# A change to a kernel

A Trainium2 kernel in raw Bass. Each change is traced through the code before it is run; then its result is given, and at the end why.

## The inputs

From the reference program:

~~~python
kernel_name = 'mk_adaln_d1_jaxref_r8_f70f1d'
~~~

The reference program's inputs, by name, type and shape:

~~~text
L0_attn_q: float32 [16, 256, 128]
L0_attn_Wq: float32 [128, 128]
L0_attn_bq: float32 [128]
L0_attn_Wk: float32 [128, 128]
L0_attn_bk: float32 [128]
L0_attn_Wv: float32 [128, 128]
L0_attn_bv: float32 [128]
L0_attn_Wo: float32 [128, 128]
L0_attn_bo: float32 [128]
L0_attn_rel_table: float32 [129, 8]
L0_ffn_rw1: float32 [128, 512]
L0_ffn_rb1: float32 [512]
L0_ffn_rw2: float32 [512, 8]
L0_ffn_rb2: float32 [8]
L0_ffn_w1: float32 [8, 128, 512]
L0_ffn_b1: float32 [8, 512]
L0_ffn_w2: float32 [8, 512, 128]
L0_ffn_b2: float32 [8, 128]
L0_c: float32 [16, 128]
L0_wmod: float32 [128, 768]
~~~

## The kernel

This version passes the check below. Parts that the changes do not touch are left out, as marked.

~~~python
import concourse.bass as bass
from concourse import mybir
from contextlib import ExitStack
B, S, E = 16, 256, 128
H, D = 16, 8
REL = 64
HID, EXP = 512, 8
EPS = 1e-5
TT = B * S // 128
JB = S // 128
FP = mybir.dt.float32
FR = mybir.dt.float32r
U32 = mybir.dt.uint32
ALU = mybir.AluOpType
ACT = mybir.ActivationFunctionType
AX = mybir.AxisListType
def rep(ap, axis, n):
    shape = list(ap.shape)
    shape.insert(axis, n)
    return ap.unsqueeze(axis).broadcast_to(shape)
HG = H // 4
PAIRS = H // 2
STEPS = B * PAIRS
AHEAD = 6
SLOTS = 8
STAGES = 4
RINGS = 4
RW = 3 * REL
PITCH = 320
BASES = (2 * REL - 1, 0)
COLS = (0, S - RW)
FIRST = slice(0, 4)
REST = slice(4, TT)
LATE = B - 2
SENDS = {b: (b - 5,) for b in range(5, B - 1)}
SENDS[B - 1] = B - 6, B - 5
START = 7
M_SLOTS = ((("q23", 1),), (("k01", 1),), (("k23", 1),), (("logits", -3), ("v", 1)),
           (("y", -1), ("nh", 2)), (("u01", -2),), (("u23", -2),), (("q01", 2),))
X_SLOTS = ((), (("rank", -4),), (("turn", -2),), (("tally", 1 - B),), (("rows", -3),), (("back", -2),), (("t", -1),), ())
W_SLOTS = ((2, (1,)), (3, (0,)), (3, (1,)), None, (0, (0, 1)), (1, (0,)), (1, (1,)), (2, (0,)))
# ... lines 42 to 48 stand in the diff
M_FULL, X_FULL, M_TAKEN, X_TAKEN = {}, {}, {}, {}
def list_jobs(of, done, slots, last, filled, taken):
    full = dve = act = 0
    for b in range(B):
        for p in range(PAIRS):
            jobs = [(name, b + shift) for name, shift in slots[p]
                    if 0 <= b + shift < B and (name != "rank" or (b + shift) % 2)
                    and (name != "tally" or b == B - 1)]
            done[b, p] = full, dve, act
            if jobs:
                of[b, p] = jobs
                full += 1
                by_act = sum(name in BY_ACT for name, _ in jobs)
                act += by_act
                dve += len(jobs) - by_act
                filled.update({job: full for job in jobs})
                taken.update({job: (dve, act) for job in jobs})
    done["end"] = full, dve, act
    for job in last:
        full += 1
        act += int(job[0] in BY_ACT)
        dve += int(job[0] not in BY_ACT)
        filled[job], taken[job] = full, (dve, act)
list_jobs(M_OF, M_DONE, M_SLOTS, M_LAST, M_FULL, M_TAKEN)
list_jobs(X_OF, X_DONE, X_SLOTS, X_LAST, X_FULL, X_TAKEN)
def so_far(done, b, p):
    n = PAIRS * b + p + 1
    at = n // PAIRS, n % PAIRS
    return done[at] if at in done else done["end"]
CT = 512
CHUNKS = B * S // CT
CK = CT // 128
EARLY = slice(0, 2 * CK)
LATER = slice(2 * CK, TT)
HK = HID // 128
TOKENS = B * S
ET = 384
EK = ET // 128
MOST = -(-TOKENS // ET)
AREA = TOKENS + ET
ROW = E + 1
JOBS = (2 * TOKENS + EXP * (ET - 1)) // ET
UNUSED = EXP * AREA
KNOWN = 12
FULL = -(-(2 * S * KNOWN - EXP * (ET - 1)) // ET)
HELD = 10
# ... lines 95 to 101 stand in the diff
    x_v = q.rearrange("b (n p) e -> p (b n) e", p=128)
    out_v = out.rearrange("b (n p) e -> p (b n) e", p=128)
    with ExitStack() as ctx:
        def sb(name, shape, dt=FP):
            return ctx.enter_context(nc.sbuf_tensor(name, shape, dt))
        X = sb("X", [128, TT, E])
        ident = sb("ident", [128, 128])
        modT = sb("modT", [128, 6, B])
        mv = sb("mv", [128, TT, 2])
        rstd = sb("rstd", [128, TT])
        rw1_s = sb("rw1_s", [128, HID])
        rw2_s = sb("rw2_s", [128, HK, 128])
        rb1T = sb("rb1T", [128, HK])
        rb2T = sb("rb2T", [128, 1])
        b1T = sb("b1T", [128, EXP, HK])
        b2T = sb("b2T", [128, EXP])
        rows = sb("rows", [128, 2, RINGS, 2, ROW])
        slot_u = sb("slot_u", [128, 2, TT], U32)
        earlier = sb("earlier", [128, TT + 1, EXP])
        ones = sb("ones", [128, 128])
        p2 = sb("p2", [128, TT])
        firstrow = sb("firstrow", [128, JOBS], U32)
        expert = sb("expert", [128, JOBS], U32)
        fill = sb("fill", [128, EK, ROW])
        slots_d = nc.dram_tensor("slots_d", (UNUSED + ET, ROW), FP, kind="Internal").ap()
        filled = ctx.enter_context(nc.semaphore("filled"))
        sent = [ctx.enter_context(nc.semaphore(f"sent{k}")) for k in range(RINGS)]
        ahead = [(rw1_s[:], rw1),
                 (rw2_s[:, :, 0:EXP], rw2.rearrange("(k p) e -> p k e", p=128)),
                 (rb1T[:], rb1.rearrange("(k p) -> p k", p=128)),
                 (rb2T[0:EXP, :], rb2.rearrange("(e a) -> e a", a=1)),
                 (b1T[:], b1.rearrange("x (k p) -> p x k", p=128)),
                 (b2T[:], b2.rearrange("x p -> p x"))]
        pairs_d = nc.dram_tensor("pairs_d", (EXP, 2, 128, 2, HID), FP, kind="Internal").ap()
        block = ctx.enter_context(nc.Block(no_gpsimd_drain=True))
        def sm(name):
            return ctx.enter_context(nc.semaphore(name))
        planned = sm("planned")
        attention(nc, block, sm, planned, x_v, X, ident, modT, mv, rstd, Wq, bq, Wk, bk, Wv, bv, Wo, bo, rel, c, wmod,
                  ahead, rw1_s, rb1T, rw2_s, rb2T, w1, w2, pairs_d, rows, slot_u, earlier, ones,
                  slots_d, sent, p2, firstrow, expert, fill, filled, b1T, b2T, out_v)
def past(engine, semaphore, count):
    if not isinstance(count, int) or count > 0:
        engine.wait_ge(semaphore, count)
def shifted(b, p, n):
    return b + (p + n) // PAIRS, (p + n) % PAIRS
def before(b, p):
    return shifted(b, p, -1)
def attention(nc, block, sm, planned, x_v, X, ident, modT, mv, rstd, Wq, bq, Wk, bk, Wv, bv, Wo, bo, rel, c, wmod,
              ahead, rw1_s, rb1T, rw2_s, rb2T, w1, w2, pairs_d, rows, slot_u, earlier, ones,
              slots_d, sent, p2, firstrow, expert, fill, filled, b1T, b2T, out_v):
    ctx = ExitStack()
    with ctx:
# ... lines 155 to 184 left out
        stats = t("stats", [128, TT, 6])
        tmp = t("tmp", [128, TT])
# ... lines 187 to 210 left out
        logit = t("logit", [128, TT, EXP])
# ... lines 212 to 215 left out
        chosen = t("chosen", [128, 2, TT, EXP])
# ... lines 217 to 219 left out
        vals = t("vals", [128, 2, TT, EXP])
        v12 = t("v12", [128, 2, TT])
        token = t("token", [128, 2, TT])
# ... lines 223 to 225 left out
        total = t("total", [128, EXP])
# ... lines 227 to 257 left out
        y1 = t("y1", [128, TT, E])
        y2 = t("y2", [128, TT, E])
# ... lines 260 to 268 left out
        p1 = t("p1", [128, TT])
# ... lines 270 to 305 left out
        halved, squashed, measured, norm2_done, mix_done, mix_late, choice, slot_link, slotted, moved = (
            sm("halved"), sm("squashed"), sm("measured"), sm("norm2_done"), sm("mix_done"),
            sm("mix_late"), sm("choice"), sm("slot_link"), sm("slotted"), sm("moved"))
        consts_done, totalled, counted, table = sm("consts_done"), sm("totalled"), sm("counted"), sm("table")
# ... lines 310 to 451 left out
        def _(pool):
# ... lines 453 to 465 left out
            def stack(b, par, i):
# ... lines 467 to 472 left out
                pool.tensor_tensor(dst[:, par, at, :], xqk[:, i, :, :], part[:].bitcast(FP), ALU.subtract)\
                    .then_inc(stack_done, 1)
            def normalise(b):
                at = slice(2 * b, 2 * b + 2)
                then(pool.tensor_tensor(nrm[:], X[:, at, :], mv[:, at, 0:1].broadcast_to([128, 2, E]), ALU.subtract))
                pool.tensor_tensor(nrm[:], nrm[:], rep(rstd[:, at], 2, E), ALU.mult).then_inc(nrm_done, 1)
            def split_piece(n):
# ... lines 480 to 483 left out
                pool.tensor_tensor(pair[:, 1, :], raw[:], pair[:, 0, :].bitcast(FP), ALU.subtract)\
# ... lines 485 to 499 left out
            pool.iota(earlier[:, 0, :], [[AREA // 128, EXP]], base=0, channel_multiplier=0,
# ... lines 501 to 518 left out
            def normalise_again(r):
                at = slice(2 * r, 2 * r + 2)
                pool.wait_ge(measured, 2 * r + 2)
                past(pool, x_full, X_FULL["turn", r - 1] if r > 0 else 0)
                then(pool.tensor_scalar(var2[:], mv2[:, :, 1], EPS, None, ALU.add))
                then(pool.tensor_tensor(rstd2[:], var2[:], power[:], ALU.pow))
                then(pool.tensor_tensor(tmp2[:], rstd2[:], rstd2[:], ALU.mult))
                then(pool.tensor_tensor(tmp2[:], tmp2[:], var2[:], ALU.mult))
                then(pool.tensor_scalar(tmp2[:], tmp2[:], -0.5, 1.5, ALU.mult, ALU.add))
                then(pool.tensor_tensor(rstd2[:], rstd2[:], tmp2[:], ALU.mult))
                then(pool.tensor_tensor(n2[:], X[:, at, :], mv2[:, :, 0:1].broadcast_to([128, 2, E]), ALU.subtract))
                pool.tensor_tensor(n2[:], n2[:], rep(rstd2[:], 2, E), ALU.mult).then_inc(norm2_done, 1)
# ... lines 531 to 534 left out
            def fill_rows(r):
                pool.wait_ge(x_act, X_TAKEN["back", r][1])
                pool.tensor_copy(rows[:, 1, r % RINGS, :, 0:E], rows[:, 0, r % RINGS, :, 0:E])
                pool.tensor_copy(rows[:, :, r % RINGS, :, E:ROW].rearrange("p j k a -> p j (k a)"),
                                 token[:, :, 2 * r:2 * r + 2]).then_inc(moved, 1)
            def send(r):
                pool.wait_ge(slotted, r // 2 + 1)
                pool.wait_ge(moved, r + 1)
                for j in range(2):
                    for k in range(2):
                        n = 2 * r + k
                        pool.indirect_dma_start(
                            out=slots_d,
                            out_offset=bass.IndirectOffsetOnAxis(ap=slot_u[:, j, n:n + 1], axis=0),
                            in_=rows[:, j, r % RINGS, k, :], in_offset=None).then_inc(sent[r % RINGS], 16)
            def send_result(j):
                pool.wait_ge(y_rows, j + 1)
                for k in range(EK):
                    pool.indirect_dma_start(
                        out=results_d,
                        out_offset=bass.IndirectOffsetOnAxis(ap=row_u[:, j, k:k + 1], axis=0),
                        in_=y[:, j % HELD, k, :], in_offset=None, bounds_check=2 * TOKENS - 1,
                        oob_is_err=False).then_inc(y_sent[j % HELD], 16)
            for b in range(B):
                live = b < B - 1
                if b > 1:
                    normalise_again(b - 2)
                if b > 0:
                    widen(b - 1)
                if b > 2:
                    mix(b - 3, 1)
                if live:
                    if b == 0:
                        pool.wait_ge(job_done, START + 1)
                    else:
                        pool.wait_ge(m_dve, so_far(M_DONE, b - 1, 7)[1])
                    stack(b + 1, (b + 1) % 2, 0)
                if live:
                    pool.wait_ge(m_dve, so_far(M_DONE, b, 0)[1])
                    stack(b + 1, (b + 1) % 2, 1)
                if b < B - 2:
                    if b == 0:
                        pool.wait_ge(rstd_done, 2)
                        pool.wait_ge(job_full, START)
                    else:
                        pool.wait_ge(m_full, so_far(M_DONE, b - 1, 4)[0])
                    normalise(b + 2)
                if live:
                    pool.wait_ge(m_dve, so_far(M_DONE, b, 1)[1])
                    stack(b + 1, (b + 1) % 2, 2)
                for r in SENDS.get(b, ()):
                    send(r)
                if live:
                    pool.wait_ge(m_dve, so_far(M_DONE, b, 2)[1])
                    stack(b + 1, (b + 1) % 2, 3)
                split_piece(b)
                if b > 1:
                    fill_rows(b - 2)
                if b > 1:
                    mix(b - 2, 0)
# ... lines 595 to 602 stand in the diff
            send(B - 2)
            send(B - 1)
            for j in range(JOBS):
                send_result(j)
            for c in range(CHUNKS):
                at = slice(CK * c, CK * c + CK)
                pool.wait_ge(gated, c + 1)
                pool.tensor_tensor(y2[:, at, :], y2[:, at, :], X[:, at, :], ALU.add).then_inc(added, 1)
        @block.scalar
        def _(act):
            act.dma_start(relA[:], rel[0:128, :]).then_inc(rel_in, 16)
            for k, w in enumerate((Wq, Wk)):
                act.dma_start(Wqk_in[:, k, :], w).then_inc(qk_in, 16)
            act.wait_ge(c_in, 16)
            act.activation(c_e[:], c_s[:], ACT.Exp, scale=-1.0).then_inc(c_done, 1)
            act.wait_ge(zeroed, 1)
            act.wait_ge(qk_in, 32)
            for k, scale in enumerate((1.0, -float(D) ** -0.5)):
                i = act.activation(Wqk[:, k, :, 0:3, :],
                                   rep(Wqk_in[:, k, :].rearrange("p (h d) -> p h d", d=D), 2, 3),
                                   ACT.Copy, scale=scale)
            i.then_inc(spaced, 1)
            act.wait_ge(b_rows_in, 32)
            for k, scale in enumerate((1.0, -float(D) ** -0.5)):
                i = act.activation(b_row[:, k, :, 0:3, :],
                                   rep(b_in[:, k, :].rearrange("p (h d) -> p h d", d=D), 2, 3),
                                   ACT.Copy, scale=scale)
            i.then_inc(b_spaced, 1)
            for n, at in enumerate((FIRST, REST)):
                act.wait_ge(var_done, n + 1)
                act.activation(rstd[:, at], mv[:, at, 1], ACT.Sqrt).then_inc(sqrt_done, 1)
            def exps(b, p):
                s = PAIRS * b + p
                past(act, turned, 2 * (s - 1))
                if p == 0:
                    past(act, linv_done, b - 1)
                for k in range(4):
                    h, q = k // 2, k % 2
                    act.wait_ge(max_done, 4 * s + k + 1)
                    a = 2 * (p % 2) + h
                    act.activation(P[:, p % 2, h, q, :], NS[:, p % 2, h, q, :], ACT.Exp, scale=-1.0,
                                   bias=nmax[:, p % 2, k:k + 1],
                                   accum_out=lsum[:, b % 2, q, a, p // 2:p // 2 + 1]).then_inc(exp_done, 1)
            def gather(b, p):
                s = PAIRS * b + p
                for h in range(2):
                    act.wait_ge(turned, 2 * s + h + 1)
                    if p % 2 == 0 and h == 0:
                        past(act, values_done, HG * b + p // 2 - 1)
                    act.activation(PT[:, (p // 2) % 2, 2 * (p % 2) + h, :], psT[:, h, :], ACT.Copy)\
                        .then_inc(pt_done, 1)
            def take(name, b, bank):
                if name == "nh":
# ... lines 656 to 669 left out
            def back(r, src):
                past(act, sent[r % RINGS], 64 * (r // RINGS))
                act.activation(rows[:, 0, r % RINGS, :, 0:E], src, ACT.Copy).then_inc(x_act, 1)
            def step(b, p):
# ... lines 674 to 683 left out
                for name, of in X_OF.get((b, p), ()):
                    if name in BY_ACT:
                        act.wait_ge(x_full, X_DONE[b, p][0] + 1)
                        act.wait_ge(dist_out, min(PAIRS * b + p + AHEAD + 1, STEPS))
                        back(of, spare)
                if p in (6, 7) and b > 1:
                    squash(b - 2, p - 6)
            def split_x(j):
                act.wait_ge(x_turned, j + 1)
                past(act, up, HK * (j - 1))
                act.activation(xH[:, j % 2, :], psX[:, 0:ET], ACT.Copy).then_inc(x_high, 1)
            def rows_out(j):
                act.wait_ge(y_turned, j + 1)
                past(act, y_sent[j % HELD], 16 * EK * (j // HELD))
                act.activation(y[:, j % HELD, :, :], psY[:, 0:ET].rearrange("p (k e) -> p k e", k=EK),
                               ACT.Copy).then_inc(y_rows, 1)
            def unit(j, k, e):
                act.wait_ge(up, HK * j + k + 1)
                past(act, low, HK * (j - 1) + k + 1)
                act.activation(F[:, k, :], psH[:, k % 2, 0:ET], ACT.Silu,
                               bias=b1T[:, bass.ds(e, 1), k:k + 1].rearrange("p a k -> p (a k)"))\
                    .then_inc(silu, 1)
            def split_f(j, k):
                act.wait_ge(silu, HK * j + k + 1)
                if k == 0:
                    past(act, down, j - 1)
                act.activation(FH[:, j % 2, k, :], F[:, k, :], ACT.Copy).then_inc(high, 1)
            def weighted_part(c):
                act.wait_ge(loaded[c], 32)
                if c == 0:
                    act.wait_ge(x_low, JOBS)
                past(act, summed, c - 1)
                for k in range(CK):
                    n = CK * c + k
                    i = act.activation((psX, psM)[c % 2][:, E * k:E * k + E], y1[:, n, :], ACT.Copy,
                                       scale=p1[:, n:n + 1])
                i.then_inc(weighted, 1)
            which = {}
            def part(j, k):
                if k < HK and j < JOBS:
                    if k == 0:
                        act.wait_ge(planned, 1 if j < FULL else 2)
                        which[j] = of_tile(act, j)
                    unit(j, k, which[j])
                    if k == 1 and j + 1 < JOBS:
                        split_x(j + 1)
                    if k > 0:
                        split_f(j, k - 1)
                elif k == HK and j < JOBS:
                    split_f(j, HK - 1)
                elif k == HK + 1 and j >= 2:
                    rows_out(j - 2)
            def parts(first, last):
                for n in range(first, last):
                    part(n // PARTS, n % PARTS)
            for b in range(B):
                if b == 1:
                    act.wait_ge(taken, 3)
                for p in range(PAIRS):
                    step(b, p)
# ... lines 744 to 769 stand in the diff
            act.activation(gbR[:], psM[0:B, 0:E], ACT.Copy).then_inc(gates_out, 1)
            parts(AHEAD_PARTS, PARTS * (JOBS + 2))
            act.wait_ge(probs, 1)
            act.activation(p2[:], p2[:], ACT.Exp).then_inc(probs, 1)
            act.wait_ge(probs, 5)
            for c in range(CHUNKS):
                weighted_part(c)
        @block.tensor
        def _(pe):
            pe.wait_ge(ident_done, 2)
            pe.wait_ge(rel_rows, 2)
            pe.transpose(psT[:, 0, 0:128], relR[:].rearrange("r a s d -> r (a s d)"), ident[:])
            pe.transpose(psT[:, 0, 128:129], relRb[:].rearrange("r a s d -> r (a s d)"),
                         ident[0:1, 0:1]).then_inc(rel_turned, 1)
            pe.wait_ge(c_done, 3)
            pe.transpose(psS[:, 0, 0:B], c_s[:], ident[0:B, 0:B]).then_inc(c_turned, 1)
            pe.wait_ge(c_done, 4)
            pe.wait_ge(wmod_in, 16)
            for k in range(6):
                mm = pe.matmul(psS[:, 1, B * k:B * k + B], wmod_s[:, E * k:E * k + E], cT[:],
                               start=True, stop=True)
            mm.then_inc(mod_full, 1)
            pe.wait_ge(b_spaced, 1)
            for k in range(2):
                for g in range(HG):
                    mm = pe.transpose(psT[:, 1, HG * k + g:HG * k + g + 1],
                                      b_row[:, k, 4 * g:4 * g + 4, :, :].rearrange("r a s d -> r (a s d)"),
                                      ident[0:1, 0:1])
            mm.then_inc(b_full, 1)
            pe.wait_ge(weights_in, 16 * W_DMAS)
            pe.matmul(psD[:, 1, 511:512], WoD[:], bvT[:], start=True, stop=True).then_inc(bo_full, 1)
            def project(name, b, bank, half=0):
                if name == "nh":
                    pe.wait_ge(nrm_done, b + 1)
                    for k in range(2):
                        mm = pe.transpose(bank[:, S * half + 128 * k:S * half + 128 * k + 128], nrm[:, k, :], ident[:])
                elif name == "v":
                    for k in range(JB):
                        mm = pe.matmul(bank[:, S * half + 128 * k:S * half + 128 * k + 128],
                                       hT[:, 128 * k:128 * k + 128], Wv_s[:], start=True, stop=True)
                elif name == "y":
                    pe.wait_ge(ctx_done, b + 1)
                    mm = pe.matmul(bank[:, 0:S], WoD[:], ctxT[:], start=True, stop=True)
                elif name in ("u01", "u23"):
                    pe.wait_ge(x_dve, X_TAKEN["turn", b][0])
                    if b == 0:
                        pe.wait_ge(halved, 1)
                    for n in range(2):
                        k = 2 * ("u01", "u23").index(name) + n
                        mm = pe.matmul(bank[:, S * n:S * n + S], rw1_s[:, 128 * k:128 * k + 128], h2T[:],
                                       start=True, stop=True)
                elif name == "logits":
# ... lines 822 to 836 left out
            def extra(name, r, spare):
                if name == "turn":
# ... lines 839 to 841 left out
                elif name == "back":
# ... lines 843 to 848 left out
                elif name == "tally":
                    pe.wait_ge(totalled, 1)
                    mm = pe.matmul(spare[:, 0, 0:EXP], ones[:], total[:], start=True, stop=True)
                elif name == "rows":
# ... lines 853 to 855 left out
                else:
                    m = r // 2
                    pe.wait_ge(choice, 9 * m + 9)
                    pe.matmul(spare[:, 0, 0:4 * EXP], lower[:], both[:].rearrange("p k e -> p (k e)"),
                              start=True, stop=False)
                    mm = pe.matmul(spare[:, 0, 0:4 * EXP], ones[:],
                                   earlier[:, 4 * m:4 * m + 4, :].rearrange("p k e -> p (k e)"),
# ... lines 863 to 902 left out
            def turn(b, p):
# ... lines 904 to 952 left out
            def step(b, p):
                if (b, p) > (0, 0):
                    turn(*before(b, p))
# ... lines 956 to 998 left out
                out = psH[:, k % 2, 0:ET]
                pe.matmul(out, wUp[:, j % DEEP, 0, at], xH[:, par, :], start=True, stop=False)
                pe.matmul(out, wUp[:, j % DEEP, 0, at], xL[:, par, :], start=False, stop=False)
                pe.matmul(out, wUp[:, j % DEEP, 1, at], xH[:, par, :], start=False, stop=True).then_inc(up, 1)
            def go_down(j, k):
                if k == 0:
                    pe.wait_ge(down_in[j % DEEP], arrivals(j))
                    past(pe, y_biased, j)
                pe.wait_ge(low, HK * j + k + 1)
                par, at = j % 2, slice(128 * k, 128 * k + 128)
                out = psE[:, 0:ET]
                pe.matmul(out, wDown[:, j % DEEP, 0, at], FH[:, par, k, :], start=(k == 0), stop=False)
                pe.matmul(out, wDown[:, j % DEEP, 0, at], FL[:, par, k, :], start=False, stop=False)
                mm = pe.matmul(out, wDown[:, j % DEEP, 1, at], FH[:, par, k, :], start=False, stop=(k == HK - 1))
                if k == HK - 1:
                    mm.then_inc(down, 1)
            def part(j, k):
                if k < HK:
                    if j < JOBS:
                        go_up(j, k)
                        if k == 1 and j + 1 < JOBS:
                            turn_x(j + 1)
                    return
                if k == HK and j >= 2:
                    turn_y(j - 2)
                if 0 <= j - 1 < JOBS:
                    go_down(j - 1, k - HK)
            def parts(first, last):
                for n in range(first, last):
                    part(n // PARTS, n % PARTS)
            def closing(n):
                if n < 2:
                    past(pe, m_dve, M_DONE["end"][1])
                    past(pe, dist_out, STEPS)
                    past(pe, x_dve, X_DONE["end"][1])
                    past(pe, x_act, X_DONE["end"][2])
                else:
                    past(pe, m_dve, M_TAKEN[M_LAST[n - 2]][0])
                    past(pe, m_act, M_TAKEN[M_LAST[n - 2]][1])
                project(*M_LAST[n], banks[n % 2]).then_inc(m_full, 1)
            def closing_extra(n):
                dve_done, act_done = X_TAKEN[X_LAST[n - 1]] if n else X_DONE["end"][1:]
                past(pe, dist_out, STEPS)
                past(pe, x_dve, dve_done)
                past(pe, x_act, act_done)
                extra(*X_LAST[n], area)
            for b in range(B):
                for p in range(PAIRS):
                    step(b, p)
            turn(B - 1, PAIRS - 1)
            weigh(B - 1, 2, (1,))
            closing_extra(0)
            weigh(B - 1, 3, (0, 1))
# ... lines 1052 to 1083 stand in the diff
            pe.wait_ge(planned, 2)
            pe.transpose(psM[0:B, 0:E], modT[:, 5, :], ident[:]).then_inc(gates_turned, 1)
            parts(AHEAD_PARTS, PARTS * (JOBS + 2))
            pe.wait_ge(gates_out, 1)
            pe.wait_ge(silu, HK * JOBS)
            pe.wait_ge(y_biased, JOBS)
            for b in range(B):
                mm = pe.matmul(gate(b, 1)[:, 0, :], ident[0:B, b:b + 1].broadcast_to([B, 128]), gbR[:],
                               start=True, stop=True)
                if b % 4 == 3:
                    mm.then_inc(gates_wide, 1)
        @block.vector
        def _(dve):
            linked = {"n": 0}
            def then(i):
                i.then_inc(link, 1)
                linked["n"] += 1
                dve.wait_ge(link, linked["n"])
            dve.memset(relR[:], 0.0)
            then(dve.memset(relRb[:], 0.0))
            dve.memset(Wqk[:], 0.0)
            dve.memset(b_row[:], 0.0).then_inc(zeroed, 1)
            dve.wait_ge(rel_in, 32)
            dve.tensor_copy(relR[:, :, 0:3, :], rep(rep(relA[:], 1, 3), 1, 4)).then_inc(rel_rows, 1)
            dve.tensor_copy(relRb[:, :, 0:3, :], rep(rep(relB[:], 1, 3), 1, 4)).then_inc(rel_rows, 1)
            dve.wait_ge(c_done, 1)
            dve.tensor_scalar(c_e[:], c_e[:], 1.0, None, ALU.add).then_inc(c_done, 1)
            dve.wait_ge(c_done, 2)
            then(dve.reciprocal(c_e[:], c_e[:]))
            dve.tensor_tensor(c_s[:], c_s[:], c_e[:], ALU.mult).then_inc(c_done, 1)
            dve.wait_ge(ident_done, 2)
            by_row = ident[:].rearrange("p (a s d) -> p s a d", s=4, d=D)
            dve.tensor_reduce(lowQ[:], by_row[:, 1, :, :], AX.XY, ALU.add)
            then(dve.tensor_reduce(lowK[:], by_row[:, 2, :, :], AX.XY, ALU.add))
            dve.wait_ge(c_turned, 1)
            dve.tensor_copy(cT[:], psS[:, 0, 0:B]).then_inc(c_done, 1)
            dve.wait_ge(rel_turned, 1)
            then(dve.tensor_copy(relT[:], psT[:, 0, 0:2 * REL + 1]))
            last = 2 * REL
            dve.tensor_scalar(Tf[:, 0, REL - 1:RW], relT[:], relT[:, last:last + 1], -1.0,
                              ALU.subtract, ALU.mult)
            then(dve.tensor_scalar(Tf[:, 1, 0:last + 1], relT[:], relT[:, 0:1], -1.0,
                                   ALU.subtract, ALU.mult))
            dve.tensor_copy(Tf[:, 0, 0:REL - 1], Tf[:, 0, REL - 1:REL].broadcast_to([128, REL - 1]))
            then(dve.tensor_copy(Tf[:, 1, last + 1:RW],
                                 Tf[:, 1, last:last + 1].broadcast_to([128, RW - last - 1])))
            dve.wait_ge(x_first, 16)
            statistics(then, dve, X, mv, stats, FIRST)
            dve.tensor_scalar(mv[:, FIRST, 1], mv[:, FIRST, 1], EPS, None, ALU.add).then_inc(var_done, 1)
            then(dve.tensor_scalar(Tm[:], Tf[:], lowK[:, 0:1], None, ALU.mult))
            dve.tensor_tensor(Tst[:], Tf[:], Tm[:].bitcast(FP), ALU.subtract).then_inc(table_done, 1)
            dve.wait_ge(mod_full, 1)
            then(dve.tensor_copy(modT[:].rearrange("p k b -> p (k b)"), psS[:, 1, 0:6 * B]))
# ... lines 1137 to 1142 left out
            for k in range(2):
                i = dve.tensor_scalar(nrm[:, k, :], X[:, k, :], mv[:, k, 0:1], rstd[:, k:k + 1],
                                      ALU.subtract, ALU.mult)
# ... lines 1146 to 1172 left out
            def take_extra(name, r, spare):
                if name == "turn":
# ... lines 1175 to 1178 left out
                elif name == "rank":
                    m = r // 2
                    dve.wait_ge(choice, 9 * m + 9)
# ... lines 1182 to 1224 left out
            then(moments(18, TT))
            for n in range(REST.start, TT):
# ... lines 1227 to 1264 left out
            def choose(m, n):
                dve.wait_ge(choice, 9 * m + n)
                at = slice(4 * m, 4 * m + 4)
                if n == 0:
                    dve.wait_ge(x_dve, X_TAKEN["rows", 2 * m + 1][0])
                    i = dve.tensor_tensor(ahead_of[:], rep(logit[:, at, :], 2, EXP), rep(logit[:, at, :], 3, EXP),
                                          ALU.subtract)
# ... lines 1272 to 1280 left out
                else:
                    k = n - 5
                    i = dve.tensor_tensor(earlier[:, 4 * m + k + 1, :], earlier[:, 4 * m + k, :], both[:, k, :],
                                          ALU.add)
                i.then_inc(choice, 1)
# ... lines 1286 to 1296 left out
            def slots(m, n):
                if n == 0:
                    dve.wait_ge(x_dve, X_TAKEN["rank", 2 * m + 1][0])
# ... lines 1300 to 1351 left out
            def split_x(j):
# ... lines 1353 to 1356 left out
                dve.tensor_tensor(xL[:, j % 2, :], psX[:, 0:ET], xH[:, j % 2, :].bitcast(FP), ALU.subtract)\
                    .then_inc(x_low, 1)
            def split_f(j, k):
# ... lines 1360 to 1362 left out
                dve.tensor_tensor(FL[:, j % 2, k, :], F[:, k, :], FH[:, j % 2, k, :].bitcast(FP), ALU.subtract)\
# ... lines 1364 to 1367 left out
                past(dve, y_turned, j - 1)
                dve.tensor_scalar(yE[:, j % 2, :], psE[:, 0:ET], b2T[:, bass.ds(e, 1)], None,
                                  ALU.add).then_inc(y_biased, 1)
            def part(j, k):
                if k == 0 and j >= 2:
                    add_bias(j - 2)
                if 0 < k <= HK and j < JOBS:
                    split_f(j, k - 1)
                    if k == 1 and j + 1 < JOBS:
                        split_x(j + 1)
            def parts(first, last):
                for n in range(first, last):
                    part(n // PARTS, n % PARTS)
            def take_closing(n):
                name, r = M_LAST[n]
                dve.wait_ge(m_full, M_FULL[name, r])
                take(name, r, banks[n % 2]).then_inc(m_dve, 1)
            def take_closing_extra(n):
                name, r = X_LAST[n]
                dve.wait_ge(x_full, X_FULL[name, r])
                take_extra(name, r, area)
            def jobs(at, per, extra):
                n = at.stop - at.start
                then(dve.tensor_tensor(wide[:], rep(per[:], 1, EXP), until[:], ALU.mult))
                then(dve.tensor_reduce(cum[:], wide[:], AX.X, ALU.add))
                then(dve.tensor_tensor(gone[:, 0:n, :], rep(jobno[:, 0:n], 2, EXP), rep(cum[:], 1, n), ALU.is_ge))
                then(dve.tensor_tensor(gone_t[:, 0:n, :], gone[:, 0:n, :], rep(extra, 1, n), ALU.mult))
                dve.tensor_reduce(ex[:, 0:n], gone[:, 0:n, :], AX.X, ALU.add)
                then(dve.tensor_reduce(first_f[:, 0:n], gone_t[:, 0:n, :], AX.X, ALU.add))
            def place_jobs(at):
                n = at.stop - at.start
                then(dve.tensor_scalar(first_f[:, 0:n], first_f[:, 0:n], float(ET), None, ALU.mult))
                then(dve.scalar_tensor_tensor(out=first_f[:, 0:n], in0=ex[:, 0:n], scalar=float(AREA),
                                              in1=first_f[:, 0:n], op0=ALU.mult, op1=ALU.add))
            def plan_full(n):
                at = slice(0, FULL)
                if n == 0:
                    dve.wait_ge(x_dve, so_far(X_DONE, B - 1, 3)[1])
                    then(dve.tensor_tensor(more[:], rep(cnt[:], 2, MOST), steps[:], ALU.is_ge))
                    then(dve.tensor_reduce(whole[:], more[:], AX.X, ALU.add))
                elif n == 1:
                    jobs(at, whole, whole[:])
                elif n == 2:
                    then(dve.tensor_tensor(first_f[:, at], jobno[:, at], first_f[:, at], ALU.subtract))
                    place_jobs(at)
                    dve.tensor_copy(expert[:, at], ex[:, at])
                    dve.tensor_copy(firstrow[:, at], first_f[:, at]).then_inc(planned, 1)
                else:
                    dve.memset(used[:, EXP:EXP + 1], 0.0)
                    then(dve.tensor_tensor(cum[:], cum[:], whole[:], ALU.subtract))
                    then(dve.tensor_scalar(cum[:], cum[:], -1.0, float(FULL), ALU.mult, ALU.add))
                    then(dve.scalar_tensor_tensor(out=used[:, 0:EXP], in0=cum[:], scalar=0.0, in1=whole[:],
# ... lines 1420 to 1427 stand in the diff
                then(dve.tensor_tensor(more[:], rep(cnt[:], 2, MOST), steps[:], ALU.is_gt))
                then(dve.tensor_reduce(ntile[:], more[:], AX.X, ALU.add))
                dve.tensor_tensor(whole[:], ntile[:], used[:, 1:EXP + 1], ALU.subtract)
                then(dve.tensor_tensor(ntile[:], ntile[:], used[:, 0:EXP], ALU.subtract))
                jobs(at, ntile, whole[:])
                then(dve.scalar_tensor_tensor(out=first_f[:, 0:n], in0=jobno[:, 0:n], scalar=used[:, 0:1],
                                              in1=first_f[:, 0:n], op0=ALU.add, op1=ALU.subtract))
                place_jobs(at)
                dve.tensor_scalar(ex[:, 0:n], ex[:, 0:n], float(EXP - 1), None, ALU.min)
                then(dve.tensor_scalar(first_f[:, 0:n], first_f[:, 0:n], float(UNUSED), None, ALU.min))
                dve.tensor_copy(expert[:, at], ex[:, 0:n])
                dve.tensor_copy(firstrow[:, at], first_f[:, 0:n]).then_inc(planned, 1)
            for b in range(B):
                for p in range(PAIRS):
                    step(b, p)
                    if (b, p) == (B - 1, 1):
                        dve.wait_ge(choice, 9 * KNOWN // 2)
                        dve.tensor_tensor(total[:], earlier[:, 2 * KNOWN, :], earlier[:, 0, :], ALU.subtract)\
                            .then_inc(totalled, 1)
                    elif b == B - 1 and p >= 4:
                        plan_full(p - 4)
            inverses(B - 1)
            take_closing_extra(0)
# ... lines 1451 to 1493 stand in the diff
            then(dve.tensor_reduce(v12[:], vals[:], AX.X, ALU.add))
            dve.tensor_tensor(p2[:], v12[:, 1, :], v12[:, 0, :], ALU.subtract).then_inc(probs, 1)
            dve.wait_ge(probs, 2)
            dve.tensor_scalar(p1[:], p2[:], 1.0, None, ALU.add).then_inc(probs, 1)
            dve.wait_ge(probs, 3)
            dve.reciprocal(p1[:], p1[:]).then_inc(probs, 1)
            dve.wait_ge(probs, 4)
            dve.tensor_tensor(p2[:], p2[:], p1[:], ALU.mult).then_inc(probs, 1)
            dve.wait_ge(probs, 5)
            for c in range(CHUNKS):
                at = slice(CK * c, CK * c + CK)
                dve.wait_ge(weighted, c + 1)
                for k in range(CK):
                    n = CK * c + k
                    i = dve.scalar_tensor_tensor(out=y2[:, n, :], in0=y2[:, n, :], scalar=p2[:, n:n + 1],
                                                 in1=(psX, psM)[c % 2][:, E * k:E * k + E], op0=ALU.mult,
                                                 op1=ALU.add)
                i.then_inc(summed, 1)
                dve.wait_ge(summed, c + 1)
                dve.wait_ge(gates_wide, c // 2 + 1)
                yb = y2[:, at, :].rearrange("p (b k) e -> p b k e", b=2)
                dve.tensor_tensor(yb, yb, rep(gate(2 * c, 2), 2, 2), ALU.mult).then_inc(gated, 1)
def statistics(then, dve, X, mv, stats, tiles):
    for n in range(tiles.start, tiles.stop):
        i = dve.bn_stats(stats[:, n, :], X[:, n, :])
    then(i)
    for n in range(tiles.start, tiles.stop):
        i = dve.bn_aggr(mv[:, n, :], stats[:, n, :])
    then(i)
def inverse(then, dve, rstd, mv, tmp, tiles):
    then(dve.reciprocal(rstd[:, tiles], rstd[:, tiles]))
    newton(then, dve, rstd[:, tiles], mv[:, tiles, 1], tmp[:, tiles])
def newton(then, dve, r, v, tmp):
    then(dve.tensor_tensor(tmp, r, r, ALU.mult))
    then(dve.tensor_tensor(tmp, tmp, v, ALU.mult))
    then(dve.tensor_scalar(tmp, tmp, -0.5, 1.5, ALU.mult, ALU.add))
    then(dve.tensor_tensor(r, r, tmp, ALU.mult))
_INS = ['L0_attn_q', 'L0_attn_Wq', 'L0_attn_bq', 'L0_attn_Wk', 'L0_attn_bk', 'L0_attn_Wv',
        'L0_attn_bv', 'L0_attn_Wo', 'L0_attn_bo', 'L0_attn_rel_table', 'L0_ffn_rw1', 'L0_ffn_rb1',
        'L0_ffn_rw2', 'L0_ffn_rb2', 'L0_ffn_w1', 'L0_ffn_b1', 'L0_ffn_w2', 'L0_ffn_b2', 'L0_c',
        'L0_wmod']
_OUTS = [((16, 256, 128), 'float32')]
def kernel(**inputs):
    import numpy as _np
    import concourse.bacc as _bacc
    from concourse import mybir as _mybir
    from concourse.bass_utils import run_bass_kernel_spmd as _run
    nc = _bacc.Bacc("TRN2", target_bir_lowering=False, num_devices=1)
    arrays, args = {}, []
    for name in _INS:
        a = _np.ascontiguousarray(inputs[name])
        arrays[f"in_{name}_dram"] = a
# ... lines 1546 to 1552 left out
~~~

## The check

Each version is built for the chip and then run in the instruction-level simulator with its race detector on. The run must end, and the outputs must be finite and agree with the reference within bounds. A version can fail by a data race, a semaphore race, a deadlock, NaN or inf, wrong values, a read of memory that it has not written, or a refusal by the build. The simulator fills memory that was never written with NaN and refuses most reads of bytes that still belong to an earlier tile.

## Change 1, to the kernel above

~~~diff
--- before.py
+++ after.py
@@ -42,7 +42,7 @@
 BY_ACT = ("y", "nh", "back")
 M_LAST = (("logits", B - 3), ("y", B - 1), ("u01", B - 2), ("u23", B - 2), ("logits", B - 2), ("u01", B - 1),
           ("u23", B - 1), ("logits", B - 1))
-X_LAST = (("turn", B - 2), ("rows", B - 3), ("t", B - 1), ("back", B - 2), ("rank", B - 3), ("turn", B - 1),
+X_LAST = (("turn", B - 2), ("rows", B - 3), ("t", B - 1), ("back", B - 2), ("turn", B - 1), ("rank", B - 3),
           ("rows", B - 2), ("back", B - 1), ("rows", B - 1), ("rank", B - 1))
 M_OF, X_OF = {}, {}
 M_DONE, X_DONE = {}, {}
@@ -95,7 +95,7 @@
 PARTS = 2 * HK
 DEEP = 4
 AHEAD_PARTS = PARTS * (FULL - 1) + 1
-SOONER = PARTS + 21
+SOONER = 34
 NO_ROW = 2 * TOKENS
 def program(nc, q, Wq, bq, Wk, bk, Wv, bv, Wo, bo, rel, rw1, rb1, rw2, rb2, w1, b1, w2, b2, c,
             wmod, out):
@@ -595,8 +595,8 @@
             normalise_again(B - 2)
             widen(B - 1)
             mix(B - 3, 1)
+            normalise_again(B - 1)
             fill_rows(B - 2)
-            normalise_again(B - 1)
             send(B - 4)
             send(B - 3)
             fill_rows(B - 1)
@@ -744,26 +744,20 @@
             gather(B - 1, PAIRS - 1)
             sums(B - 1)
             split_x(0)
-            parts(0, 2)
             act.wait_ge(m_full, M_FULL["y", B - 1])
             take("y", B - 1, banks[1])
-            parts(2, 3)
-            parts(3, 4)
+            parts(0, 2)
             squash(B - 2, 0)
             squash(B - 2, 1)
+            parts(2, 8)
             act.wait_ge(x_full, X_FULL["back", B - 2])
             back(B - 2, area)
-            parts(4, 10)
-            parts(10, 12)
+            parts(8, 14)
             squash(B - 1, 0)
             squash(B - 1, 1)
-            parts(12, 16)
             act.wait_ge(x_full, X_FULL["back", B - 1])
             back(B - 1, area)
-            parts(16, 17)
-            parts(17, 18)
-            parts(18, 21)
-            parts(21, SOONER)
+            parts(14, SOONER)
             pad(act, range(EXP // 2, EXP))
             parts(SOONER, AHEAD_PARTS)
             act.wait_ge(gates_turned, 1)
@@ -1052,32 +1046,32 @@
             closing(0)
             spread_l(B - 1)
             turn_x(0)
-            parts(0, 2)
             closing(1)
             closing_extra(1)
-            parts(2, 3)
             closing(2)
+            parts(0, 2)
             closing(3)
             closing_extra(2)
-            parts(3, 4)
+            parts(2, 8)
             closing_extra(3)
-            parts(4, 10)
+            parts(8, 10)
             closing(4)
             closing_extra(4)
             parts(10, 12)
             closing_extra(5)
-            closing_extra(6)
+            parts(12, 13)
             closing(5)
             closing(6)
-            parts(12, 16)
+            closing_extra(6)
+            parts(13, 16)
             closing_extra(7)
-            parts(16, 17)
+            parts(16, 20)
             closing(7)
+            parts(20, 24)
             closing_extra(8)
-            parts(17, 18)
-            parts(18, 21)
+            parts(24, 28)
             closing_extra(9)
-            parts(21, SOONER)
+            parts(28, SOONER)
             pe.wait_ge(totalled, 2)
             pe.matmul(psM[:, 0:EXP], ones[:], total[:], start=True, stop=True).then_inc(counted, 1)
             parts(SOONER, AHEAD_PARTS)
@@ -1420,8 +1414,6 @@
                                                   op0=ALU.max, op1=ALU.min))
             def plan_rest():
                 at, n = slice(FULL, JOBS), JOBS - FULL
-                dve.wait_ge(choice, 9 * B // 2)
-                dve.tensor_tensor(total[:], earlier[:, TT, :], earlier[:, 0, :], ALU.subtract).then_inc(totalled, 1)
                 dve.wait_ge(counted, 1)
                 dve.tensor_copy(cnt_u[:], psM[:, 0:EXP]).then_inc(table, 1)
                 then(dve.tensor_copy(cnt[:], psM[:, 0:EXP]))
@@ -1451,43 +1443,43 @@
             take_closing(0)
             context(B - 1)
             split_x(0)
-            parts(0, 2)
             take_closing_extra(1)
-            parts(2, 3)
             take_closing(2)
             take_closing(3)
             take_closing_extra(2)
             moments_again(B - 1)
             variance(B - 1)
-            parts(3, 4)
+            parts(0, 2)
             mix(B - 2, 0)
             mix(B - 2, 1)
             for n in range(9):
                 choose(B // 2 - 2, n)
-            parts(4, 10)
             take_closing(4)
             take_closing_extra(4)
+            parts(2, 5)
+            take_closing_extra(5)
             slots(B // 2 - 2, 0)
             slots(B // 2 - 2, 1)
-            parts(10, 12)
-            take_closing_extra(5)
-            take_closing_extra(6)
+            parts(5, 10)
             take_closing(5)
             take_closing(6)
-            parts(12, 16)
+            take_closing_extra(6)
+            parts(10, 12)
             mix(B - 1, 0)
             mix(B - 1, 1)
-            parts(16, 17)
+            parts(12, 13)
             take_closing(7)
+            parts(13, 18)
             take_closing_extra(8)
-            parts(17, 18)
             for n in range(9):
                 choose(B // 2 - 1, n)
-            parts(18, 21)
+            dve.wait_ge(choice, 9 * B // 2)
+            dve.tensor_tensor(total[:], earlier[:, TT, :], earlier[:, 0, :], ALU.subtract).then_inc(totalled, 1)
+            parts(18, 20)
             take_closing_extra(9)
             slots(B // 2 - 1, 0)
             slots(B // 2 - 1, 1)
-            parts(21, SOONER)
+            parts(20, SOONER)
             plan_rest()
             parts(SOONER, PARTS * (JOBS + 2))
             then(dve.tensor_tensor(vals[:], chosen[:], rep(logit[:], 1, 2), ALU.mult))
~~~

### Trace

**Step 1. Hunks in order.**
- `X_LAST`: `("turn", 15)` moves to index 4 and `("rank", 13)` to index 5. This touches `X_FULL`, `X_TAKEN`, `area`, `x_full` and `x_dve`.
- `SOONER`: 29 (8+21) becomes 34.
- Pool tail: `normalise_again(15)` goes before `fill_rows(14)`. It touches `n2`, `rstd2`, `norm2_done` and `moved`.
- ACT tail: `take y`, `squash` and `back` are placed differently among the `parts`.
- PE tail: closings, extras and `parts` are interleaved anew (`banks`, `area`, `psH`, `psX`, `psE`, `psY`).
- `plan_rest` loses the `choice` wait and the `total` write.
- DVE tail: a new interleave, with the `total` write after `choose(7, ·)`.

**Step 2. Constants.** `FULL` = ceil((6144−3064)/384) = 9. `PARTS` = 8, so `AHEAD_PARTS` = 65. The ranges stay contiguous. PE runs 0-2-8-10-12-13-16-20-24-28-34, ACT 0-2-8-14-34, DVE 0-2-5-10-12-13-18-20-34. No part is lost or repeated.

**Step 3. Does the swapped `X_LAST` keep the counts right?** `list_jobs` recomputes the tables from the list. PE issues extras 0 to 9 in order. DVE takes 0,1,2,4,5,6,8,9 and ACT takes 3 and 7 (`back`). `closing_extra(n)` waits for `X_TAKEN[X_LAST[n-1]]`, so `area` is free before each refill. The counts follow the move.

**Step 4. Does `turn` 15 overwrite data still needed from 14?** `h2T` is read by `u01`/`u23` of 14 (closings 2 and 3), which DVE takes before extra 4. If `back` 14 reads it too (its lines are left out), `closing_extra(4)` waits on `past(pe, x_act, act_done)` for that very job. For `rank` 13, `both` is rewritten only by `choose(7)`, behind `X_TAKEN["rows", 15]`, index 8, after rank at index 5. Both reads precede the overwrite.

**Step 5. Pool order.** `normalise_again(15)` waits for `measured` 32, from `variance(15)` on DVE, and for `X_FULL["turn", 14]`, extra 0. Neither needs `fill_rows(14)`. The old order made turn 15 wait behind `back` 14 through Pool as well; the PE wait of step 4 still enforces that. `fill_rows` keeps its wait on `x_act`, and ring 2 is guarded by `past(act, sent[...], 192)`, whose third set is sent for r=10 inside the loop. The ring reuse is unchanged.

**Step 6. Deadlock, first trips.** PE reaches `parts(0, 2)` after closing(2), which needs only logits 13 taken. Go_up(0,0) needs `split_x(0)`, which DVE issues before `take_closing_extra(1)`. ACT takes y, then runs units 0 and 1. DVE takes closings 2 and 3 and extra 2. PE issues those after `parts(0, 2)`; closing(3) needs y taken by ACT, which comes before ACT's first part. DVE's `parts(0, 2)` then need `high` 1 and `x_high` 2 from ACT's first two parts. No cycle appears there.

**Step 7. Middle trip.** ACT `parts(2, 8)` needs `up` 3 and 4, from PE parts 2 and 3, ahead of extra 3. PE parts 8 and 9 need silu 3 and 4, from ACT parts 2 and 3. ACT unit(1,1), part 9, needs `low` 2, from DVE part 2. That stands after `take_closing_extra(4)`; PE issues extra 4 before part 10, and its wait on back 14 is met before ACT part 8. PE part 11 needs silu 6 = unit(1,1), so `low` 2. DVE waits for extra 5 only after its part 4. PE part 12 needs `low` 1. Closings 5 and 6 need `u23` 14 and logits 14 taken and turn 15 taken, all earlier on DVE. This stretch advances.

**Step 8. Later trips.** PE part 19 needs silu 10 = unit(2,1), so `low` 6, DVE part 10, after extra 6 and before DVE waits for closing 7. ACT has passed `squash(15)` (closings 5, 6) and `back(15)` (extra 7) by then. PE part 20 needs `y_biased` 1: DVE part 16, after `take_closing(7)`, which PE has issued. PE part 27 needs silu 14 = unit(3,1), so `low` 10: DVE part 18, after extra 8 and `choose(7)`. Extra 8 is issued before PE part 24. PE extra 9 needs `choice` 72, already reached; DVE takes it after part 19. PE part 28 needs `y_biased` 2, DVE part 24, past extra 9. At 33, PE needs silu 16 = unit(3,3), so `low` 12, DVE part 20. The chain reaches 34 on all three engines.

**Step 9. `total` and `counted`.** `total` is written behind `choice` 72, so `earlier[:, TT, :]` is complete; the tally matmul of the old value was taken in the main loop. PE waits for `totalled` 2. Could the `psM` matmul now precede the take of rank 15, if `area` overlaps `psM`? `totalled` no longer covers that take. PE part 28, however, stands before it, and go_down(2,0) has `past(pe, y_biased, j)` with j=2, an increment DVE issues after `take_closing_extra(9)`. The Trainium skill's ScalarE/VectorE/GpSimdE queues are strict FIFO (PSUM Partial Sum Buffer), and the kernel itself lets one later increment cover earlier DVE work. Ordered.

**Step 10. PSUM accumulation.** The new order puts closings 5 and 6 between go_down(0,0) at part 12 and (0,1) at part 13, with a `psE` group open. The Trainium skill's PSUM page says a start in the same bank × quadrant clears the other group's bits. Is `psE` one of `banks`? The allocation is left out. Before the change, go_down(0,0) came after closings 5 and 6 and waited only for weights and `low` 1, neither of which covers their takes; a shared bank would have been a race in a version that passes. Likewise extra 9 stood between old parts 20 and 21, with `psE` open in `area`'s presence. So `psE` is evidently separate from both.

**Step 11. `SOONER` = 34.** ACT's `pad` and DVE's `plan_rest` now follow parts up to 33, which ask for job 4's weights and turn_x(5). The queue that loads these is in left-out lines; whether it stops for `table` before job 5's rows cannot be read. Jobs below 9 are planned by `planned` 1, so nothing printed ties them to `plan_rest`.

**Step 12. Weighing.** Every printed wait is met in order, and no buffer loses a guard. The riskiest new access is `psM` for `counted`, closed by `past(pe, y_biased, j)` and by `total` being ready. What remains is unseen bank sharing and the loading queue. The forecast is a pass.

Verdict before the run: it passes the check (chance of passing: 81 in 100).

### Result

The version passed the check. It also gave the right result on a Trainium2 chip.

## Why change 1 passed

A near version deadlocked:

~~~text
DeadlockException: Deadlock detected!
simulate(): machine quiescent with 5 timeline(s) still parked — deadlock:
  Core 0: DVE waits for PE, PE waits for DVE.
  Core 0: DVE is stuck at I-16764 (EventSemaphore, just before kernel.py:1176): x_full (Sem163) is 72 and must be >= 73. PE I-12993 (Matmult, kernel.py:855) would add 1, but comes 11 instructions after I-12978, where PE is stuck.
  Core 0: PE is stuck at I-12978 (EventSemaphore, just before kernel.py:984): y_biased (Sem244) is 1 and must be >= 2. DVE I-16782 (TensorScalarPtr, kernel.py:1363) would add 1, but comes 9 instructions after I-16764, where DVE is stuck; 27 more instructions would add to it.
[cut]
~~~

From that version to this one:

~~~diff
--- before.py
+++ after.py
@@ -1070,7 +1070,7 @@
             parts(20, 24)
             closing_extra(8)
-            parts(24, 29)
+            parts(24, 28)
             closing_extra(9)
-            parts(29, SOONER)
+            parts(28, SOONER)
             pe.wait_ge(totalled, 2)
             pe.matmul(psM[:, 0:EXP], ones[:], total[:], start=True, stop=True).then_inc(counted, 1)
~~~

The new interleave could most easily have broken at extra 9, `("rank", B - 1)`. PE now runs `parts(24, 28)`, then `closing_extra(9)`, then `parts(28, SOONER)`.

Part 28 is j=3, k=4. It calls `turn_y(1)` and then `go_down(2, 0)`, whose `past(pe, y_biased, j)` asks for 2. The second `y_biased` increment is `add_bias(1)`, in DVE part 24 (j=3, k=0). DVE reaches it in `parts(20, SOONER)`, after `take_closing_extra(9)`, which waits for `x_full` 73: 63 fills in the loop plus ten last ones. PE must therefore issue extra 9 before part 28.

The near version differs only there: `parts(24, 29)` put part 28 first. The message shows the circle. DVE waits for `x_full` 73 (it is 72), and PE waits for `y_biased` 2 (it is 1). The stuck PE wait is likely the one in `turn_y(1)`, whose lines are left out; it needs the same increment. The "27 more instructions" fit 29 jobs: one increment done, one awaited.

Part 27 is safe before extra 9. Silu 14 needs `low` 10, which DVE part 18 gives before it takes extra 9. The rule comes from the code's waits and queue orders, and the message confirms it.

The trace in hindsight. Step 8 decided it: part 28 needs `y_biased` 2, from DVE part 24, past extra 9. Its numbers recount correctly, and the near version's deadlock is that dependency reversed.

Step 6 is false in two places. "needs only logits 13 taken": closing 2 is `("u01", B - 2)`, so `project` also waits `x_dve` for turn 14; DVE takes extra 0 early, so no cycle follows. "PE issues those after `parts(0, 2)`": closing 2 is issued before `parts(0, 2)`; only closing 3 and extra 2 follow.

The `silu` waits in steps 7 and 8 rested on left-out `go_up` lines. Step 10's separate `psE` was inferred, and step 11's loading queue was unread. The result settles that neither stops this version.

To carry over. When tile parts and closing steps are interleaved anew on several engines, find for each part the increment it waits for and what its producer must take first. Here one PE part moved ahead of `closing_extra(9)` closed a cycle.
